# A change to a kernel

A Trainium2 kernel in Tile for eight cores. Each change is traced through the code before it is run; then its result is given, and at the end why.

## The inputs

From the reference program:

~~~python
kernel_name = 'mk_prb_d1_jaxref_r8_b21353'
~~~

The reference program's inputs, by name, type and shape, before any split over the cores:

~~~text
L0_attn_x: bfloat16 [1, 1024, 256]
L0_attn_Wqkv: bfloat16 [256, 768]
L0_attn_Wproj: bfloat16 [256, 256]
L0_attn_lambda_q1: bfloat16 [8]
L0_attn_lambda_k1: bfloat16 [8]
L0_attn_lambda_q2: bfloat16 [8]
L0_attn_lambda_k2: bfloat16 [8]
L0_ffn_w_gating: bfloat16 [2, 256, 1024]
L0_ffn_w_linear: bfloat16 [1024, 256]
~~~

## The kernel

This version passes the check below.

~~~python
import math
import concourse.bass as bass
from concourse import mybir
BF = mybir.dt.bfloat16
F32 = mybir.dt.float32
U16 = mybir.dt.uint16
U32 = mybir.dt.uint32
ACT = mybir.ActivationFunctionType
OP = mybir.AluOpType
AX = mybir.AxisListType
LAMBDA_INIT = 0.8 - 0.6 * math.exp(-0.3 * (2 - 1))
EPS = 1e-5
ALL8 = ("core_a", "core_b", "hbm")
C_GELU = math.sqrt(2.0 / math.pi)
TMIN = 2.0 ** -6
def input_shard_spec():
    return {
        "L0_attn_x": (None, ALL8, None),
        "L0_ffn_w_gating": (None, None, ALL8),
        "L0_ffn_w_linear": (ALL8, None),
    }
def kernel(tc, ins, outs):
    nc = tc.nc
    x = ins["L0_attn_x"]
    wqkv = ins["L0_attn_Wqkv"]
    wproj = ins["L0_attn_Wproj"]
    wg = ins["L0_ffn_w_gating"]
    wl = ins["L0_ffn_w_linear"]
    out = outs[0]
    with (
        tc.sbuf_pool(name="cst", bufs=1) as cp,
        tc.sbuf_pool(name="wrk", bufs=3) as wp,
        tc.psum_pool(name="ps", bufs=2) as pp,
    ):
        pid = nc.gpsimd.partition_id()
        x_sb = cp.tile([128, 256], BF, name="x_sb")
        nc.sync.dma_start(out=x_sb[:], in_=x[0])
        wcat = cp.tile([128, 768], BF, name="wcat")
        nc.sync.dma_start(
            out=wcat[:, 0:512].rearrange("p (g t f) -> p g t f", g=2, t=2),
            in_=wg.rearrange("g (t p) f -> p g t f", p=128),
        )
        nc.sync.dma_start(out=wcat[:, 512:768], in_=wl[:, :])
        wqkv_sb = cp.tile([128, 2, 768], BF, name="wqkv_sb")
        nc.scalar.dma_start(out=wqkv_sb[:], in_=wqkv.rearrange("(t p) f -> p t f", p=128))
        lam_sb = cp.tile([128, 4, 8], BF, name="lam_sb")
        for i, nm in enumerate(["L0_attn_lambda_q1", "L0_attn_lambda_q2", "L0_attn_lambda_k1", "L0_attn_lambda_k2"]):
            nc.gpsimd.dma_start(out=lam_sb[:, i, :], in_=ins[nm][:].partition_broadcast(128))
        wproj_sb = cp.tile([128, 2, 256], BF, name="wproj_sb")
        nc.scalar.dma_start(out=wproj_sb[:], in_=wproj.rearrange("(t p) f -> p t f", p=128))
        ident = cp.tile([128, 128], BF, name="ident")
        nc.gpsimd.memset(ident[:], 0.0)
        nc.gpsimd.affine_select(out=ident[:], in_=ident[:], compare_op=OP.not_equal, fill=1.0,
                                base=0, pattern=[[-1, 128]], channel_multiplier=1)
        nhalf = cp.tile([128, 16], F32, name="nhalf")
        nc.gpsimd.memset(nhalf[:], -0.5)
        v_sb = cp.tile([128, 8, 2, 17], BF, name="v_sb")
        nc.vector.memset(v_sb[:], 1.0)
        wq_pad = cp.tile([128, 2, 4, 32], BF, name="wq_pad")
        wk_pad = cp.tile([128, 2, 4, 32], BF, name="wk_pad")
        nc.vector.memset(wq_pad[:], 0.0)
        nc.vector.memset(wk_pad[:], 0.0)
        wv = cp.tile([128, 2, 32], BF, name="wv")
        every_x = cp.tile([128, 8, 256], BF, name="every_x")
        wall = cp.tile([128, 8, 768], BF, name="wall")
        groups = [[0, 1, 2, 3], [4, 5, 6], [7]]
        dall = [cp.tile([128, len(g), 8, 32], BF, name=f"dall{i}") for i, g in enumerate(groups)]
        every_y = cp.tile([128, 8, 256], BF, name="every_y")
        def quant(dst, src, n, tag, eng=nc.vector):
            e = wp.tile([128, n], U16, name=tag + "e", bufs=1)
            eng.tensor_scalar(out=e[:], in0=src.bitcast(U16), scalar1=0x7F80, scalar2=None, op0=OP.bitwise_and)
            m = wp.tile([128, n], BF, name=tag + "m", bufs=1)
            eng.tensor_scalar(out=m[:], in0=e[:].bitcast(BF), scalar1=TMIN, scalar2=24.0, op0=OP.max, op1=OP.mult)
            s = wp.tile([128, n], BF, name=tag + "s", bufs=1)
            eng.tensor_tensor(out=s[:], in0=src, in1=m[:], op=OP.add)
            eng.tensor_tensor(out=dst, in0=s[:], in1=m[:], op=OP.subtract)
        with tc.collective(
            replica_groups=[list(range(8))],
            shared_outs=[every_x[:], wall[:], every_y[:]] + [d[:] for d in dall],
            sems=3 + len(groups),
        ) as cc:
            sems = cc.sems
            st = cp.tile([128, 6], F32, name="st")
            nc.vector.bn_stats(out=st[:], in_=x_sb[:])
            mv = cp.tile([128, 2], F32, name="mv")
            nc.vector.bn_aggr(out=mv[:], in_=st[:])
            ve = cp.tile([128, 1], F32, name="ve")
            nc.vector.tensor_scalar(out=ve[:], in0=mv[:, 1:2], scalar1=EPS, scalar2=None, op0=OP.add)
            rstd = cp.tile([128, 1], F32, name="rstd")
            nc.gpsimd.tensor_tensor(out=rstd[:], in0=ve[:], in1=nhalf[:, 0:1], op=OP.pow)
            xn = cp.tile([128, 256], F32, name="xn")
            nc.vector.tensor_scalar(out=xn[:], in0=x_sb[:], scalar1=mv[:, 0:1], scalar2=rstd[:],
                                    op0=OP.subtract, op1=OP.mult)
            xnb = cp.tile([128, 256], BF, name="xnb")
            nc.vector.tensor_copy(out=xnb[:], in_=xn[:])
            pt = pp.tile([128, 2, 128], BF, name="pt", tag="mi")
            for t in range(2):
                nc.tensor.transpose(out=pt[:, t, :], in_=xnb[:, t * 128:(t + 1) * 128], identity=ident[:])
            xnT = cp.tile([128, 256], BF, name="xnT")
            nc.vector.tensor_copy(out=xnT[:], in_=pt[:].rearrange("p a b -> p (a b)"))
            cc.remote_dma_broadcast_einops(every_x[:], xnT[:], remote_sem=sems[0], repeat="R p f -> S p R f")
            wq8 = cp.tile([128, 768], BF, name="wq8")
            quant(wq8[:], wcat[:], 768, "wq")
            cc.remote_dma_broadcast_einops(wall[:], wq8[:], remote_sem=sems[1], repeat="R p f -> S p R f")
            for dst, base in ((wq_pad, 0), (wk_pad, 128)):
                for t in range(2):
                    nc.gpsimd.tensor_copy(
                        out=dst[:, :, 2 * t:2 * t + 2, 0:8],
                        in_=wqkv_sb[:, :, bass.ds(pid * 16 + (base + 256 * t), 16)].rearrange("p k (h d) -> p k h d", h=2),
                    )
            nc.gpsimd.tensor_copy(out=wv[:], in_=wqkv_sb[:, :, bass.ds(pid * 32 + 512, 32)])
            xe = cp.tile([128, 256], U32, name="xe")
            nc.vector.tensor_scalar(out=xe[:], in0=xn[:].bitcast(U32), scalar1=0x7F800000, scalar2=None, op0=OP.bitwise_and)
            xm = cp.tile([128, 256], F32, name="xm")
            nc.vector.tensor_scalar(out=xm[:], in0=xe[:].bitcast(F32), scalar1=TMIN, scalar2=24.0, op0=OP.max, op1=OP.mult)
            xs = cp.tile([128, 256], BF, name="xs")
            nc.vector.tensor_tensor(out=xs[:], in0=xn[:], in1=xm[:], op=OP.add)
            xq = cp.tile([128, 256], BF, name="xq")
            nc.vector.tensor_tensor(out=xq[:], in0=xs[:], in1=xm[:], op=OP.subtract)
            pt2 = pp.tile([128, 2, 128], BF, name="pt2", tag="mi")
            for t in range(2):
                nc.tensor.transpose(out=pt2[:, t, :], in_=xq[:, t * 128:(t + 1) * 128], identity=ident[:])
            xqT = cp.tile([128, 2, 128], BF, name="xqT")
            nc.vector.tensor_copy(out=xqT[:], in_=pt2[:])
            lp = cp.tile([128, 2, 8], F32, name="lp")
            nc.vector.tensor_tensor(out=lp[:], in0=lam_sb[:, 0:2, :], in1=lam_sb[:, 2:4, :], op=OP.mult)
            ls = cp.tile([128, 2], F32, name="ls")
            nc.vector.reduce_sum(out=ls[:], in_=lp[:], axis=AX.X)
            le = cp.tile([128, 2], F32, name="le")
            nc.scalar.activation(out=le[:], in_=ls[:], func=ACT.Exp)
            nlam = cp.tile([128, 1], F32, name="nlam")
            nc.vector.tensor_tensor(out=nlam[:], in0=le[:, 1:2], in1=le[:, 0:1], op=OP.subtract)
            nc.vector.tensor_scalar(out=nlam[:], in0=nlam[:], scalar1=-LAMBDA_INIT, scalar2=None, op0=OP.add)
            cc.wait_inc(sems[0], 16, acquire=[every_x[:]])
            qT = cp.tile([128, 1024], BF, name="qT")
            kT = cp.tile([128, 1024], BF, name="kT")
            ex = every_x[:].rearrange("p r (t f) -> p r t f", t=2)
            for (r0, r1) in ((0, 2), (2, 4), (4, 8)):
                n = (r1 - r0) * 128
                ps = pp.tile([128, 2, 512], F32, name="ps", tag="S")
                for qk, w in enumerate((wq_pad, wk_pad)):
                    for t in range(2):
                        nc.tensor.matmul(ps[:, qk, 0:n], lhsT=w[:, t].rearrange("p a b -> p (a b)"),
                                         rhs=ex[:, r0:r1, t, :], start=(t == 0), stop=(t == 1))
                nc.scalar.copy(out=qT[:, r0 * 128:r1 * 128], in_=ps[:, 0, 0:n])
                nc.vector.tensor_copy(out=kT[:, r0 * 128:r1 * 128], in_=ps[:, 1, 0:n])
                pv = pp.tile([128, 4, 32], F32, name="pv", tag="mi")
                for r in range(r0, r1):
                    for t in range(2):
                        nc.tensor.matmul(pv[:, r - r0, :], lhsT=ex[:, r, t, :], rhs=wv[:, t, :],
                                         start=(t == 0), stop=(t == 1))
                nc.vector.tensor_copy(out=v_sb[:, r0:r1, :, 0:16],
                                      in_=pv[:, 0:r1 - r0, :].rearrange("p r (h d) -> p r h d", h=2))
            blocks = [(i, j) for i in range(8) for j in [i] + list(range(i))]
            acc = {}
            first = {}
            def emit_group(gi):
                g = groups[gi]
                n = len(g)
                a = acc[gi]
                rec = wp.tile([128, n * 4], F32, name="rec", tag="rec", bufs=2)
                nc.vector.reciprocal(out=rec[:], in_=a[:, 0:n * 4, 16])
                A = wp.tile([128, n * 4, 16], F32, name="A", tag="A", bufs=2)
                nc.vector.tensor_tensor(out=A[:], in0=a[:, 0:n * 4, 0:16],
                                        in1=rec[:].unsqueeze(2).to_broadcast([128, n * 4, 16]), op=OP.mult)
                Av = A[:].rearrange("p (n t h) d -> p n t (h d)", n=n, t=2)
                df = wp.tile([128, n * 2, 16], F32, name="df", tag="df", bufs=2)
                nc.vector.scalar_tensor_tensor(out=df[:].rearrange("p (n h) d -> p n (h d)", n=n), in0=Av[:, :, 1, :],
                                               scalar=nlam[:], in1=Av[:, :, 0, :], op0=OP.mult, op1=OP.add)
                sq = wp.tile([128, n * 2, 16], F32, name="sq", tag="sq", bufs=2)
                nc.vector.tensor_tensor(out=sq[:], in0=df[:], in1=df[:], op=OP.mult)
                ss = wp.tile([128, n * 2], F32, name="ss", tag="ss", bufs=2)
                nc.vector.reduce_sum(out=ss[:], in_=sq[:], axis=AX.X)
                k = 1.0 / (1.0 - LAMBDA_INIT) ** 2
                nc.vector.tensor_scalar(out=ss[:], in0=ss[:], scalar1=k / 16.0, scalar2=k * EPS, op0=OP.mult, op1=OP.add)
                rr = wp.tile([128, n * 2], F32, name="rr", tag="rr", bufs=2)
                nc.gpsimd.tensor_tensor(out=rr[:], in0=ss[:], in1=nhalf[:, 0:n * 2], op=OP.pow)
                dn = wp.tile([128, n * 32], BF, name="dn", tag=f"dn{gi}", bufs=1)
                nc.vector.tensor_tensor(out=dn[:].rearrange("p (m d) -> p m d", d=16), in0=df[:],
                                        in1=rr[:].unsqueeze(2).to_broadcast([128, n * 2, 16]), op=OP.mult)
                cc.remote_dma_broadcast_einops(dall[gi][:], dn[:].rearrange("p (n f) -> p n f", n=n), remote_sem=sems[3 + gi],
                                               repeat="R p n f -> S p n R f")
            def attn_units(lo, hi):
                for u in range(lo, hi):
                    blk = blocks[u * 4:(u + 1) * 4]
                    for p in range(2):
                        su = pp.tile([128, 2, 4, 128], F32, name="su", tag="S")
                        for bi, (i, j) in enumerate(blk):
                            for h in range(2):
                                r = 32 * (2 * p + h)
                                nc.tensor.matmul(su[:, h, bi, :], lhsT=kT[r:r + 8, j * 128:(j + 1) * 128],
                                                 rhs=qT[r:r + 8, i * 128:(i + 1) * 128], start=True, stop=True)
                        pr = wp.tile([128, 2, 4, 128], BF, name="pr", tag="pr", bufs=4)
                        nc.scalar.activation(out=pr[:], in_=su[:], func=ACT.Exp, scale=1.0 / math.sqrt(8.0))
                        for bi, (i, j) in enumerate(blk):
                            if i == j:
                                nc.gpsimd.affine_select(out=pr[:, :, bi, :], in_=pr[:, :, bi, :], compare_op=OP.is_ge,
                                                        fill=0.0, base=0, pattern=[[0, 2], [1, 128]], channel_multiplier=-1)
                        for bi, (i, j) in enumerate(blk):
                            gi = [k for k, g in enumerate(groups) if i in g][0]
                            if gi not in acc:
                                acc[gi] = pp.tile([128, 28, 17], F32, name="acc", tag="acc")
                            for h in range(2):
                                m = (i - groups[gi][0]) * 4 + 2 * p + h
                                nc.tensor.matmul(acc[gi][:, m, :], lhsT=pr[:, h, bi, :], rhs=v_sb[:, j, h, :],
                                                 start=(gi not in first), stop=(j == max(i - 1, 0)),
                                                 skip_group_check=True)
                                first[gi] = True
                    for gi, g in enumerate(groups):
                        if blk and any(b == (g[-1], max(g[-1] - 1, 0)) for b in blk):
                            emit_group(gi)
            attn_units(0, 5)
            cc.wait_inc(sems[1], 16, acquire=[wall[:]])
            gu = cp.tile([128, 2, 8, 128], BF, name="gu")
            for c in range(4):
                pg = pp.tile([128, 2, 2, 128], F32, name="pg", tag="mi")
                for hh in range(2):
                    for g in range(2):
                        for t in range(2):
                            nc.tensor.matmul(pg[:, g, hh, :],
                                             lhsT=wall[:, 2 * c + hh, (g * 2 + t) * 128:(g * 2 + t + 1) * 128],
                                             rhs=xqT[:, t, :], start=(t == 0), stop=(t == 1))
                nc.vector.tensor_copy(out=gu[:, :, 2 * c:2 * c + 2, :], in_=pg[:])
            gg = gu[:, 0].rearrange("p a b -> p (a b)")
            uu = gu[:, 1].rearrange("p a b -> p (a b)")
            act = cp.tile([128, 1024], BF, name="act")
            actq = cp.tile([128, 1024], BF, name="actq")
            s1 = cp.tile([128, 1024], F32, name="s1")
            nc.gpsimd.tensor_tensor(out=s1[:], in0=gg, in1=gg, op=OP.mult)
            nc.vector.tensor_scalar(out=s1[:], in0=s1[:], scalar1=0.044715, scalar2=1.0, op0=OP.mult, op1=OP.add)
            s2 = cp.tile([128, 1024], F32, name="s2")
            nc.vector.tensor_tensor(out=s2[:], in0=s1[:], in1=gg, op=OP.mult)
            th = cp.tile([128, 1024], F32, name="th")
            nc.scalar.activation(out=th[:], in_=s2[:], func=ACT.Tanh, scale=C_GELU)
            ge = cp.tile([128, 1024], BF, name="ge")
            nc.vector.scalar_tensor_tensor(out=ge[:], in0=th[:], scalar=1.0, in1=gg, op0=OP.add, op1=OP.mult)
            nc.vector.scalar_tensor_tensor(out=act[:], in0=ge[:], scalar=0.5, in1=uu, op0=OP.mult, op1=OP.mult)
            quant(actq[:], act[:], 1024, "aq")
            po = pp.tile([128, 256], F32, name="po", tag="mi")
            for k in range(8):
                nc.tensor.matmul(po[:], lhsT=actq[:, k * 128:(k + 1) * 128], rhs=wall[:, k, 512:768],
                                 start=(k == 0), stop=(k == 7))
            ff = cp.tile([128, 256], BF, name="ff")
            nc.vector.tensor_copy(out=ff[:], in_=po[:])
            yy = cp.tile([128, 256], BF, name="yy")
            nc.vector.tensor_tensor(out=yy[:], in0=ff[:], in1=x_sb[:], op=OP.add)
            cc.remote_dma_broadcast_einops(every_y[:], yy[:], remote_sem=sems[2], repeat="R p f -> S p R f")
            attn_units(5, 9)
            cc.wait_inc(sems[2], 16, acquire=[every_y[:]])
            for gi, g in enumerate(groups):
                cc.wait_inc(sems[3 + gi], 16, acquire=[dall[gi][:]])
                for ii, i in enumerate(g):
                    pd = pp.tile([128, 2, 128], BF, name="pd", tag="mi")
                    for t in range(2):
                        nc.tensor.transpose(out=pd[:, t, :], in_=dall[gi][:, ii, 4 * t:4 * t + 4, :].rearrange("p a b -> p (a b)"),
                                            identity=ident[:])
                    dT = wp.tile([128, 2, 128], BF, name="dT", tag="dT", bufs=2)
                    nc.vector.tensor_copy(out=dT[:], in_=pd[:])
                    pf = pp.tile([128, 256], F32, name="pf", tag="mi")
                    for t in range(2):
                        nc.tensor.matmul(pf[:], lhsT=dT[:, t, :], rhs=wproj_sb[:, t, :], start=(t == 0), stop=(t == 1))
                    fo = wp.tile([128, 256], BF, name="fo", tag="fo", bufs=3)
                    nc.vector.tensor_tensor(out=fo[:], in0=pf[:], in1=every_y[:, i, :], op=OP.add)
                    nc.sync.dma_start(out=out[0, i * 128:(i + 1) * 128, :], in_=fo[:])
~~~

## The check

Each version is built for the chip and then run in the instruction-level simulator with its race detector on. The run must end, and the outputs must be finite and agree with the reference within bounds. A version can fail by a data race, a semaphore race, a deadlock, NaN or inf, wrong values, a read of memory that it has not written, or a refusal by the build. The simulator fills memory that was never written with NaN and refuses most reads of bytes that still belong to an earlier tile. Tile gives a tile its slot at its first write; tiles of one tag take their slots in the order in which the code first writes them, while other ready work may be reordered; a deadlock over slots is found when the kernel is built.

## Change 1, to the kernel above

~~~diff
--- before.py
+++ after.py
@@ -45,7 +45,7 @@
         nc.scalar.dma_start(out=wqkv_sb[:], in_=wqkv.rearrange("(t p) f -> p t f", p=128))
         lam_sb = cp.tile([128, 4, 8], BF, name="lam_sb")
         for i, nm in enumerate(["L0_attn_lambda_q1", "L0_attn_lambda_q2", "L0_attn_lambda_k1", "L0_attn_lambda_k2"]):
-            nc.gpsimd.dma_start(out=lam_sb[:, i, :], in_=ins[nm][:].partition_broadcast(128))
+            nc.sync.dma_start(out=lam_sb[:, i, :], in_=ins[nm][:].partition_broadcast(128))
         wproj_sb = cp.tile([128, 2, 256], BF, name="wproj_sb")
         nc.scalar.dma_start(out=wproj_sb[:], in_=wproj.rearrange("(t p) f -> p t f", p=128))
         ident = cp.tile([128, 128], BF, name="ident")
@@ -64,44 +64,41 @@
         every_x = cp.tile([128, 8, 256], BF, name="every_x")
         wall = cp.tile([128, 8, 768], BF, name="wall")
         groups = [[0, 1, 2, 3], [4, 5, 6], [7]]
+        steps = [1, 2, 3, 4, 4, 4, 4, 4, 4, 4, 2]
         dall = [cp.tile([128, len(g), 8, 32], BF, name=f"dall{i}") for i, g in enumerate(groups)]
         every_y = cp.tile([128, 8, 256], BF, name="every_y")
-        def quant(dst, src, n, tag, eng=nc.vector):
-            e = wp.tile([128, n], U16, name=tag + "e", bufs=1)
-            eng.tensor_scalar(out=e[:], in0=src.bitcast(U16), scalar1=0x7F80, scalar2=None, op0=OP.bitwise_and)
-            m = wp.tile([128, n], BF, name=tag + "m", bufs=1)
-            eng.tensor_scalar(out=m[:], in0=e[:].bitcast(BF), scalar1=TMIN, scalar2=24.0, op0=OP.max, op1=OP.mult)
-            s = wp.tile([128, n], BF, name=tag + "s", bufs=1)
-            eng.tensor_tensor(out=s[:], in0=src, in1=m[:], op=OP.add)
-            eng.tensor_tensor(out=dst, in0=s[:], in1=m[:], op=OP.subtract)
-        with tc.collective(
-            replica_groups=[list(range(8))],
-            shared_outs=[every_x[:], wall[:], every_y[:]] + [d[:] for d in dall],
-            sems=3 + len(groups),
-        ) as cc:
+        SC = 1.0 / math.sqrt(8.0)
+        KR = 1.0 / (1.0 - LAMBDA_INIT) ** 2
+        with (
+            tc.collective(
+                replica_groups=[list(range(8))],
+                shared_outs=[every_x[:], wall[:], every_y[:]] + [d[:] for d in dall],
+                sems=3 + len(groups),
+            ) as cc,
+            tc.manual_schedule(),
+        ):
             sems = cc.sems
+            V = nc.vector
             st = cp.tile([128, 6], F32, name="st")
-            nc.vector.bn_stats(out=st[:], in_=x_sb[:])
+            V.bn_stats(out=st[:], in_=x_sb[:])
             mv = cp.tile([128, 2], F32, name="mv")
-            nc.vector.bn_aggr(out=mv[:], in_=st[:])
+            V.bn_aggr(out=mv[:], in_=st[:])
             ve = cp.tile([128, 1], F32, name="ve")
-            nc.vector.tensor_scalar(out=ve[:], in0=mv[:, 1:2], scalar1=EPS, scalar2=None, op0=OP.add)
+            V.tensor_scalar(out=ve[:], in0=mv[:, 1:2], scalar1=EPS, scalar2=None, op0=OP.add)
             rstd = cp.tile([128, 1], F32, name="rstd")
             nc.gpsimd.tensor_tensor(out=rstd[:], in0=ve[:], in1=nhalf[:, 0:1], op=OP.pow)
-            xn = cp.tile([128, 256], F32, name="xn")
-            nc.vector.tensor_scalar(out=xn[:], in0=x_sb[:], scalar1=mv[:, 0:1], scalar2=rstd[:],
-                                    op0=OP.subtract, op1=OP.mult)
             xnb = cp.tile([128, 256], BF, name="xnb")
-            nc.vector.tensor_copy(out=xnb[:], in_=xn[:])
-            pt = pp.tile([128, 2, 128], BF, name="pt", tag="mi")
+            V.tensor_scalar(out=xnb[:], in0=x_sb[:], scalar1=mv[:, 0:1], scalar2=rstd[:],
+                            op0=OP.subtract, op1=OP.mult)
+            pt = pp.tile([128, 2, 128], BF, name="pt", tag="A", bufs=1)
             for t in range(2):
                 nc.tensor.transpose(out=pt[:, t, :], in_=xnb[:, t * 128:(t + 1) * 128], identity=ident[:])
+            xn = cp.tile([128, 256], F32, name="xn")
+            V.tensor_scalar(out=xn[:], in0=x_sb[:], scalar1=mv[:, 0:1], scalar2=rstd[:],
+                            op0=OP.subtract, op1=OP.mult)
             xnT = cp.tile([128, 256], BF, name="xnT")
-            nc.vector.tensor_copy(out=xnT[:], in_=pt[:].rearrange("p a b -> p (a b)"))
+            V.tensor_copy(out=xnT[:], in_=pt[:].rearrange("p a b -> p (a b)"))
             cc.remote_dma_broadcast_einops(every_x[:], xnT[:], remote_sem=sems[0], repeat="R p f -> S p R f")
-            wq8 = cp.tile([128, 768], BF, name="wq8")
-            quant(wq8[:], wcat[:], 768, "wq")
-            cc.remote_dma_broadcast_einops(wall[:], wq8[:], remote_sem=sems[1], repeat="R p f -> S p R f")
             for dst, base in ((wq_pad, 0), (wk_pad, 128)):
                 for t in range(2):
                     nc.gpsimd.tensor_copy(
@@ -109,156 +106,249 @@
                         in_=wqkv_sb[:, :, bass.ds(pid * 16 + (base + 256 * t), 16)].rearrange("p k (h d) -> p k h d", h=2),
                     )
             nc.gpsimd.tensor_copy(out=wv[:], in_=wqkv_sb[:, :, bass.ds(pid * 32 + 512, 32)])
+            wqe = cp.tile([128, 768], U16, name="wqe")
+            wqm = cp.tile([128, 768], BF, name="wqm")
+            wqs = cp.tile([128, 768], BF, name="wqs")
+            wq8 = cp.tile([128, 768], BF, name="wq8")
             xe = cp.tile([128, 256], U32, name="xe")
-            nc.vector.tensor_scalar(out=xe[:], in0=xn[:].bitcast(U32), scalar1=0x7F800000, scalar2=None, op0=OP.bitwise_and)
             xm = cp.tile([128, 256], F32, name="xm")
-            nc.vector.tensor_scalar(out=xm[:], in0=xe[:].bitcast(F32), scalar1=TMIN, scalar2=24.0, op0=OP.max, op1=OP.mult)
             xs = cp.tile([128, 256], BF, name="xs")
-            nc.vector.tensor_tensor(out=xs[:], in0=xn[:], in1=xm[:], op=OP.add)
             xq = cp.tile([128, 256], BF, name="xq")
-            nc.vector.tensor_tensor(out=xq[:], in0=xs[:], in1=xm[:], op=OP.subtract)
-            pt2 = pp.tile([128, 2, 128], BF, name="pt2", tag="mi")
+            lp = cp.tile([128, 2, 8], F32, name="lp")
+            ls = cp.tile([128, 2], F32, name="ls")
+            le = cp.tile([128, 2], F32, name="le")
+            nlam = cp.tile([128, 1], F32, name="nlam")
+            V.tensor_scalar(out=wqe[:], in0=wcat[:].bitcast(U16), scalar1=0x7F80, scalar2=None, op0=OP.bitwise_and)
+            V.tensor_scalar(out=xe[:], in0=xn[:].bitcast(U32), scalar1=0x7F800000, scalar2=None, op0=OP.bitwise_and)
+            V.tensor_scalar(out=wqm[:], in0=wqe[:].bitcast(BF), scalar1=TMIN, scalar2=24.0, op0=OP.max, op1=OP.mult)
+            V.tensor_scalar(out=xm[:], in0=xe[:].bitcast(F32), scalar1=TMIN, scalar2=24.0, op0=OP.max, op1=OP.mult)
+            V.tensor_tensor(out=wqs[:], in0=wcat[:], in1=wqm[:], op=OP.add)
+            V.tensor_tensor(out=xs[:], in0=xn[:], in1=xm[:], op=OP.add)
+            V.tensor_tensor(out=wq8[:], in0=wqs[:], in1=wqm[:], op=OP.subtract)
+            cc.remote_dma_broadcast_einops(wall[:], wq8[:], remote_sem=sems[1], repeat="R p f -> S p R f")
+            V.tensor_tensor(out=xq[:], in0=xs[:], in1=xm[:], op=OP.subtract)
+            V.tensor_tensor(out=lp[:], in0=lam_sb[:, 0:2, :], in1=lam_sb[:, 2:4, :], op=OP.mult)
+            pt2 = pp.tile([128, 2, 128], BF, name="pt2", tag="A", bufs=1)
             for t in range(2):
                 nc.tensor.transpose(out=pt2[:, t, :], in_=xq[:, t * 128:(t + 1) * 128], identity=ident[:])
+            V.reduce_sum(out=ls[:], in_=lp[:], axis=AX.X)
+            nc.scalar.activation(out=le[:], in_=ls[:], func=ACT.Exp)
             xqT = cp.tile([128, 2, 128], BF, name="xqT")
-            nc.vector.tensor_copy(out=xqT[:], in_=pt2[:])
-            lp = cp.tile([128, 2, 8], F32, name="lp")
-            nc.vector.tensor_tensor(out=lp[:], in0=lam_sb[:, 0:2, :], in1=lam_sb[:, 2:4, :], op=OP.mult)
-            ls = cp.tile([128, 2], F32, name="ls")
-            nc.vector.reduce_sum(out=ls[:], in_=lp[:], axis=AX.X)
-            le = cp.tile([128, 2], F32, name="le")
-            nc.scalar.activation(out=le[:], in_=ls[:], func=ACT.Exp)
-            nlam = cp.tile([128, 1], F32, name="nlam")
-            nc.vector.tensor_tensor(out=nlam[:], in0=le[:, 1:2], in1=le[:, 0:1], op=OP.subtract)
-            nc.vector.tensor_scalar(out=nlam[:], in0=nlam[:], scalar1=-LAMBDA_INIT, scalar2=None, op0=OP.add)
+            V.tensor_copy(out=xqT[:], in_=pt2[:])
+            V.tensor_tensor(out=nlam[:], in0=le[:, 1:2], in1=le[:, 0:1], op=OP.subtract)
+            V.tensor_scalar(out=nlam[:], in0=nlam[:], scalar1=-LAMBDA_INIT, scalar2=None, op0=OP.add)
             cc.wait_inc(sems[0], 16, acquire=[every_x[:]])
             qT = cp.tile([128, 1024], BF, name="qT")
             kT = cp.tile([128, 1024], BF, name="kT")
             ex = every_x[:].rearrange("p r (t f) -> p r t f", t=2)
-            for (r0, r1) in ((0, 2), (2, 4), (4, 8)):
+            def qk_proj(r0, r1, on_act):
                 n = (r1 - r0) * 128
-                ps = pp.tile([128, 2, 512], F32, name="ps", tag="S")
+                ps = pp.tile([128, 2, 256], F32, name="ps", tag="B", bufs=1)
                 for qk, w in enumerate((wq_pad, wk_pad)):
                     for t in range(2):
                         nc.tensor.matmul(ps[:, qk, 0:n], lhsT=w[:, t].rearrange("p a b -> p (a b)"),
                                          rhs=ex[:, r0:r1, t, :], start=(t == 0), stop=(t == 1))
-                nc.scalar.copy(out=qT[:, r0 * 128:r1 * 128], in_=ps[:, 0, 0:n])
-                nc.vector.tensor_copy(out=kT[:, r0 * 128:r1 * 128], in_=ps[:, 1, 0:n])
-                pv = pp.tile([128, 4, 32], F32, name="pv", tag="mi")
-                for r in range(r0, r1):
+                if on_act:
+                    nc.scalar.copy(out=qT[:, r0 * 128:r1 * 128], in_=ps[:, 0, 0:n])
+                else:
+                    V.tensor_copy(out=qT[:, r0 * 128:r1 * 128], in_=ps[:, 0, 0:n])
+                V.tensor_copy(out=kT[:, r0 * 128:r1 * 128], in_=ps[:, 1, 0:n])
+            def v_proj():
+                pv = pp.tile([128, 8, 32], F32, name="pv", tag="A", bufs=1)
+                for r in range(8):
                     for t in range(2):
-                        nc.tensor.matmul(pv[:, r - r0, :], lhsT=ex[:, r, t, :], rhs=wv[:, t, :],
+                        nc.tensor.matmul(pv[:, r, :], lhsT=ex[:, r, t, :], rhs=wv[:, t, :],
                                          start=(t == 0), stop=(t == 1))
-                nc.vector.tensor_copy(out=v_sb[:, r0:r1, :, 0:16],
-                                      in_=pv[:, 0:r1 - r0, :].rearrange("p r (h d) -> p r h d", h=2))
+                V.tensor_copy(out=v_sb[:, :, :, 0:16], in_=pv[:].rearrange("p r (h d) -> p r h d", h=2))
             blocks = [(i, j) for i in range(8) for j in [i] + list(range(i))]
+            cuts = [0]
+            for n in steps:
+                cuts.append(cuts[-1] + n)
+            assert cuts[-1] == len(blocks)
             acc = {}
             first = {}
-            def emit_group(gi):
+            prs = {}
+            gof = {i: gi for gi, g in enumerate(groups) for i in g}
+            def scores(k):
+                blk = blocks[cuts[k]:cuts[k + 1]]
+                sus = [pp.tile([128, 2, 4, 128], F32, name="su", tag="S", bufs=3) for _ in range(2)]
+                for bi, (i, j) in enumerate(blk):
+                    for p in range(2):
+                        for h in range(2):
+                            r = 32 * (2 * p + h)
+                            nc.tensor.matmul(sus[p][:, h, bi, :], lhsT=kT[r:r + 8, j * 128:(j + 1) * 128],
+                                             rhs=qT[r:r + 8, i * 128:(i + 1) * 128], start=True, stop=True)
+                prs[k] = []
+                for p in range(2):
+                    nb = len(blk)
+                    pr = wp.tile([128, 2, 4, 128], BF, name="pr", tag="pr", bufs=6)
+                    nc.scalar.activation(out=pr[:, :, 0:nb, :], in_=sus[p][:, :, 0:nb, :], func=ACT.Exp, scale=SC)
+                    for bi, (i, j) in enumerate(blk):
+                        if i == j:
+                            nc.gpsimd.affine_select(out=pr[:, :, bi, :], in_=pr[:, :, bi, :], compare_op=OP.is_ge,
+                                                    fill=0.0, base=0, pattern=[[0, 2], [1, 128]], channel_multiplier=-1)
+                    prs[k].append(pr)
+            def values(k, p):
+                blk = blocks[cuts[k]:cuts[k + 1]]
+                for bi, (i, j) in enumerate(blk):
+                    gi = gof[i]
+                    if gi not in acc:
+                        acc[gi] = pp.tile([128, 28, 17], F32, name="acc", tag="A", bufs=1)
+                    for h in range(2):
+                        m = (i - groups[gi][0]) * 4 + 2 * p + h
+                        nc.tensor.matmul(acc[gi][:, m, :], lhsT=prs[k][p][:, h, bi, :], rhs=v_sb[:, j, h, :],
+                                         start=(gi not in first), stop=(j == max(i - 1, 0)), skip_group_check=True)
+                        first[gi] = True
+            def normalise(gi):
                 g = groups[gi]
                 n = len(g)
                 a = acc[gi]
                 rec = wp.tile([128, n * 4], F32, name="rec", tag="rec", bufs=2)
-                nc.vector.reciprocal(out=rec[:], in_=a[:, 0:n * 4, 16])
+                V.reciprocal(out=rec[:], in_=a[:, 0:n * 4, 16])
                 A = wp.tile([128, n * 4, 16], F32, name="A", tag="A", bufs=2)
-                nc.vector.tensor_tensor(out=A[:], in0=a[:, 0:n * 4, 0:16],
-                                        in1=rec[:].unsqueeze(2).to_broadcast([128, n * 4, 16]), op=OP.mult)
+                V.tensor_tensor(out=A[:], in0=a[:, 0:n * 4, 0:16],
+                                in1=rec[:].unsqueeze(2).to_broadcast([128, n * 4, 16]), op=OP.mult)
                 Av = A[:].rearrange("p (n t h) d -> p n t (h d)", n=n, t=2)
                 df = wp.tile([128, n * 2, 16], F32, name="df", tag="df", bufs=2)
-                nc.vector.scalar_tensor_tensor(out=df[:].rearrange("p (n h) d -> p n (h d)", n=n), in0=Av[:, :, 1, :],
-                                               scalar=nlam[:], in1=Av[:, :, 0, :], op0=OP.mult, op1=OP.add)
+                V.scalar_tensor_tensor(out=df[:].rearrange("p (n h) d -> p n (h d)", n=n), in0=Av[:, :, 1, :],
+                                       scalar=nlam[:], in1=Av[:, :, 0, :], op0=OP.mult, op1=OP.add)
                 sq = wp.tile([128, n * 2, 16], F32, name="sq", tag="sq", bufs=2)
-                nc.vector.tensor_tensor(out=sq[:], in0=df[:], in1=df[:], op=OP.mult)
+                V.tensor_tensor(out=sq[:], in0=df[:], in1=df[:], op=OP.mult)
                 ss = wp.tile([128, n * 2], F32, name="ss", tag="ss", bufs=2)
-                nc.vector.reduce_sum(out=ss[:], in_=sq[:], axis=AX.X)
-                k = 1.0 / (1.0 - LAMBDA_INIT) ** 2
-                nc.vector.tensor_scalar(out=ss[:], in0=ss[:], scalar1=k / 16.0, scalar2=k * EPS, op0=OP.mult, op1=OP.add)
+                V.reduce_sum(out=ss[:], in_=sq[:], axis=AX.X)
+                V.tensor_scalar(out=ss[:], in0=ss[:], scalar1=KR / 16.0, scalar2=KR * EPS, op0=OP.mult, op1=OP.add)
                 rr = wp.tile([128, n * 2], F32, name="rr", tag="rr", bufs=2)
                 nc.gpsimd.tensor_tensor(out=rr[:], in0=ss[:], in1=nhalf[:, 0:n * 2], op=OP.pow)
+                return df, rr
+            def send(gi, df, rr):
+                n = len(groups[gi])
                 dn = wp.tile([128, n * 32], BF, name="dn", tag=f"dn{gi}", bufs=1)
-                nc.vector.tensor_tensor(out=dn[:].rearrange("p (m d) -> p m d", d=16), in0=df[:],
-                                        in1=rr[:].unsqueeze(2).to_broadcast([128, n * 2, 16]), op=OP.mult)
+                V.tensor_tensor(out=dn[:].rearrange("p (m d) -> p m d", d=16), in0=df[:],
+                                in1=rr[:].unsqueeze(2).to_broadcast([128, n * 2, 16]), op=OP.mult)
                 cc.remote_dma_broadcast_einops(dall[gi][:], dn[:].rearrange("p (n f) -> p n f", n=n), remote_sem=sems[3 + gi],
                                                repeat="R p n f -> S p n R f")
-            def attn_units(lo, hi):
-                for u in range(lo, hi):
-                    blk = blocks[u * 4:(u + 1) * 4]
-                    for p in range(2):
-                        su = pp.tile([128, 2, 4, 128], F32, name="su", tag="S")
-                        for bi, (i, j) in enumerate(blk):
-                            for h in range(2):
-                                r = 32 * (2 * p + h)
-                                nc.tensor.matmul(su[:, h, bi, :], lhsT=kT[r:r + 8, j * 128:(j + 1) * 128],
-                                                 rhs=qT[r:r + 8, i * 128:(i + 1) * 128], start=True, stop=True)
-                        pr = wp.tile([128, 2, 4, 128], BF, name="pr", tag="pr", bufs=4)
-                        nc.scalar.activation(out=pr[:], in_=su[:], func=ACT.Exp, scale=1.0 / math.sqrt(8.0))
-                        for bi, (i, j) in enumerate(blk):
-                            if i == j:
-                                nc.gpsimd.affine_select(out=pr[:, :, bi, :], in_=pr[:, :, bi, :], compare_op=OP.is_ge,
-                                                        fill=0.0, base=0, pattern=[[0, 2], [1, 128]], channel_multiplier=-1)
-                        for bi, (i, j) in enumerate(blk):
-                            gi = [k for k, g in enumerate(groups) if i in g][0]
-                            if gi not in acc:
-                                acc[gi] = pp.tile([128, 28, 17], F32, name="acc", tag="acc")
-                            for h in range(2):
-                                m = (i - groups[gi][0]) * 4 + 2 * p + h
-                                nc.tensor.matmul(acc[gi][:, m, :], lhsT=pr[:, h, bi, :], rhs=v_sb[:, j, h, :],
-                                                 start=(gi not in first), stop=(j == max(i - 1, 0)),
-                                                 skip_group_check=True)
-                                first[gi] = True
-                    for gi, g in enumerate(groups):
-                        if blk and any(b == (g[-1], max(g[-1] - 1, 0)) for b in blk):
-                            emit_group(gi)
-            attn_units(0, 5)
-            cc.wait_inc(sems[1], 16, acquire=[wall[:]])
             gu = cp.tile([128, 2, 8, 128], BF, name="gu")
-            for c in range(4):
-                pg = pp.tile([128, 2, 2, 128], F32, name="pg", tag="mi")
+            act = cp.tile([128, 1024], BF, name="act")
+            actq = cp.tile([128, 1024], BF, name="actq")
+            s1 = cp.tile([128, 1024], F32, name="s1")
+            s2 = cp.tile([128, 1024], F32, name="s2")
+            th = cp.tile([128, 1024], F32, name="th")
+            ge = cp.tile([128, 1024], BF, name="ge")
+            ae = cp.tile([128, 1024], U16, name="ae")
+            am = cp.tile([128, 1024], BF, name="am")
+            asm = cp.tile([128, 1024], BF, name="asm")
+            def ffn_up(c):
+                pg = pp.tile([128, 2, 2, 128], F32, name="pg", tag="B", bufs=1)
                 for hh in range(2):
                     for g in range(2):
                         for t in range(2):
                             nc.tensor.matmul(pg[:, g, hh, :],
                                              lhsT=wall[:, 2 * c + hh, (g * 2 + t) * 128:(g * 2 + t + 1) * 128],
                                              rhs=xqT[:, t, :], start=(t == 0), stop=(t == 1))
-                nc.vector.tensor_copy(out=gu[:, :, 2 * c:2 * c + 2, :], in_=pg[:])
-            gg = gu[:, 0].rearrange("p a b -> p (a b)")
-            uu = gu[:, 1].rearrange("p a b -> p (a b)")
-            act = cp.tile([128, 1024], BF, name="act")
-            actq = cp.tile([128, 1024], BF, name="actq")
-            s1 = cp.tile([128, 1024], F32, name="s1")
-            nc.gpsimd.tensor_tensor(out=s1[:], in0=gg, in1=gg, op=OP.mult)
-            nc.vector.tensor_scalar(out=s1[:], in0=s1[:], scalar1=0.044715, scalar2=1.0, op0=OP.mult, op1=OP.add)
-            s2 = cp.tile([128, 1024], F32, name="s2")
-            nc.vector.tensor_tensor(out=s2[:], in0=s1[:], in1=gg, op=OP.mult)
-            th = cp.tile([128, 1024], F32, name="th")
-            nc.scalar.activation(out=th[:], in_=s2[:], func=ACT.Tanh, scale=C_GELU)
-            ge = cp.tile([128, 1024], BF, name="ge")
-            nc.vector.scalar_tensor_tensor(out=ge[:], in0=th[:], scalar=1.0, in1=gg, op0=OP.add, op1=OP.mult)
-            nc.vector.scalar_tensor_tensor(out=act[:], in0=ge[:], scalar=0.5, in1=uu, op0=OP.mult, op1=OP.mult)
-            quant(actq[:], act[:], 1024, "aq")
-            po = pp.tile([128, 256], F32, name="po", tag="mi")
-            for k in range(8):
-                nc.tensor.matmul(po[:], lhsT=actq[:, k * 128:(k + 1) * 128], rhs=wall[:, k, 512:768],
-                                 start=(k == 0), stop=(k == 7))
-            ff = cp.tile([128, 256], BF, name="ff")
-            nc.vector.tensor_copy(out=ff[:], in_=po[:])
-            yy = cp.tile([128, 256], BF, name="yy")
-            nc.vector.tensor_tensor(out=yy[:], in0=ff[:], in1=x_sb[:], op=OP.add)
-            cc.remote_dma_broadcast_einops(every_y[:], yy[:], remote_sem=sems[2], repeat="R p f -> S p R f")
-            attn_units(5, 9)
+                V.tensor_copy(out=gu[:, :, 2 * c:2 * c + 2, :], in_=pg[:])
+            def ffn_gelu_a(f):
+                sl = slice(f * 512, (f + 1) * 512)
+                gg = gu[:, 0].rearrange("p a b -> p (a b)")[:, sl]
+                V.tensor_tensor(out=s1[:, sl], in0=gg, in1=gg, op=OP.mult)
+                V.tensor_scalar(out=s1[:, sl], in0=s1[:, sl], scalar1=0.044715, scalar2=1.0, op0=OP.mult, op1=OP.add)
+                V.tensor_tensor(out=s2[:, sl], in0=s1[:, sl], in1=gg, op=OP.mult)
+                nc.scalar.activation(out=th[:, sl], in_=s2[:, sl], func=ACT.Tanh, scale=C_GELU)
+            def ffn_gelu_b(f):
+                sl = slice(f * 512, (f + 1) * 512)
+                gg = gu[:, 0].rearrange("p a b -> p (a b)")[:, sl]
+                uu = gu[:, 1].rearrange("p a b -> p (a b)")[:, sl]
+                V.scalar_tensor_tensor(out=ge[:, sl], in0=th[:, sl], scalar=1.0, in1=gg, op0=OP.add, op1=OP.mult)
+                V.scalar_tensor_tensor(out=act[:, sl], in0=ge[:, sl], scalar=0.5, in1=uu, op0=OP.mult, op1=OP.mult)
+                V.tensor_scalar(out=ae[:, sl], in0=act[:, sl].bitcast(U16), scalar1=0x7F80, scalar2=None, op0=OP.bitwise_and)
+                V.tensor_scalar(out=am[:, sl], in0=ae[:, sl].bitcast(BF), scalar1=TMIN, scalar2=24.0, op0=OP.max, op1=OP.mult)
+                V.tensor_tensor(out=asm[:, sl], in0=act[:, sl], in1=am[:, sl], op=OP.add)
+                V.tensor_tensor(out=actq[:, sl], in0=asm[:, sl], in1=am[:, sl], op=OP.subtract)
+            def ffn_down():
+                po = pp.tile([128, 256], F32, name="po", tag="B", bufs=1)
+                for k in range(8):
+                    nc.tensor.matmul(po[:], lhsT=actq[:, k * 128:(k + 1) * 128], rhs=wall[:, k, 512:768],
+                                     start=(k == 0), stop=(k == 7))
+                ff = cp.tile([128, 256], BF, name="ff")
+                V.tensor_copy(out=ff[:], in_=po[:])
+                yy = cp.tile([128, 256], BF, name="yy")
+                V.tensor_tensor(out=yy[:], in0=ff[:], in1=x_sb[:], op=OP.add)
+                cc.remote_dma_broadcast_einops(every_y[:], yy[:], remote_sem=sems[2], repeat="R p f -> S p R f")
+            def project(gi, ii, tag):
+                i = groups[gi][ii]
+                bufs = 3 if tag == "S" else 1
+                pd = pp.tile([128, 2, 128], BF, name="pd", tag=tag, bufs=bufs)
+                for t in range(2):
+                    nc.tensor.transpose(out=pd[:, t, :], in_=dall[gi][:, ii, 4 * t:4 * t + 4, :].rearrange("p a b -> p (a b)"),
+                                        identity=ident[:])
+                dT = wp.tile([128, 2, 128], BF, name="dT", tag="dT", bufs=2)
+                V.tensor_copy(out=dT[:], in_=pd[:])
+                pf = pp.tile([128, 256], F32, name="pf", tag=tag, bufs=bufs)
+                for t in range(2):
+                    nc.tensor.matmul(pf[:], lhsT=dT[:, t, :], rhs=wproj_sb[:, t, :], start=(t == 0), stop=(t == 1))
+                fo = wp.tile([128, 256], BF, name="fo", tag="fo", bufs=3)
+                V.tensor_tensor(out=fo[:], in0=pf[:], in1=every_y[:, i, :], op=OP.add)
+                nc.sync.dma_start(out=out[0, i * 128:(i + 1) * 128, :], in_=fo[:])
+            qk_proj(0, 1, True)
+            scores(0)
+            qk_proj(1, 2, True)
+            scores(1)
+            v_proj()
+            qk_proj(2, 4, False)
+            scores(2)
+            values(0, 0)
+            values(0, 1)
+            qk_proj(4, 6, False)
+            values(1, 0)
+            scores(3)
+            values(1, 1)
+            qk_proj(6, 8, False)
+            values(2, 0)
+            cc.wait_inc(sems[1], 16, acquire=[wall[:]])
+            scores(4)
+            values(2, 1)
+            values(3, 0)
+            ffn_up(0)
+            scores(5)
+            values(3, 1)
+            d0 = normalise(0)
+            values(4, 0)
+            ffn_up(1)
+            scores(6)
+            send(0, *d0)
+            values(4, 1)
+            values(5, 0)
+            ffn_gelu_a(0)
+            ffn_up(2)
+            scores(7)
+            ffn_gelu_b(0)
+            values(5, 1)
+            values(6, 0)
+            ffn_up(3)
+            scores(8)
+            ffn_gelu_a(1)
+            values(6, 1)
+            values(7, 0)
+            scores(9)
+            ffn_gelu_b(1)
+            values(7, 1)
+            values(8, 0)
+            ffn_down()
+            scores(10)
+            values(8, 1)
+            d1 = normalise(1)
+            values(9, 0)
+            values(9, 1)
+            send(1, *d1)
+            values(10, 0)
+            values(10, 1)
             cc.wait_inc(sems[2], 16, acquire=[every_y[:]])
-            for gi, g in enumerate(groups):
-                cc.wait_inc(sems[3 + gi], 16, acquire=[dall[gi][:]])
-                for ii, i in enumerate(g):
-                    pd = pp.tile([128, 2, 128], BF, name="pd", tag="mi")
-                    for t in range(2):
-                        nc.tensor.transpose(out=pd[:, t, :], in_=dall[gi][:, ii, 4 * t:4 * t + 4, :].rearrange("p a b -> p (a b)"),
-                                            identity=ident[:])
-                    dT = wp.tile([128, 2, 128], BF, name="dT", tag="dT", bufs=2)
-                    nc.vector.tensor_copy(out=dT[:], in_=pd[:])
-                    pf = pp.tile([128, 256], F32, name="pf", tag="mi")
-                    for t in range(2):
-                        nc.tensor.matmul(pf[:], lhsT=dT[:, t, :], rhs=wproj_sb[:, t, :], start=(t == 0), stop=(t == 1))
-                    fo = wp.tile([128, 256], BF, name="fo", tag="fo", bufs=3)
-                    nc.vector.tensor_tensor(out=fo[:], in0=pf[:], in1=every_y[:, i, :], op=OP.add)
-                    nc.sync.dma_start(out=out[0, i * 128:(i + 1) * 128, :], in_=fo[:])
+            cc.wait_inc(sems[3], 16, acquire=[dall[0][:]])
+            d2 = normalise(2)
+            for ii in range(4):
+                project(0, ii, "S")
+            send(2, *d2)
+            cc.wait_inc(sems[4], 16, acquire=[dall[1][:]])
+            for ii in range(3):
+                project(1, ii, "S")
+            cc.wait_inc(sems[5], 16, acquire=[dall[2][:]])
+            project(2, 0, "S")
~~~

### Trace

1. Hunks in order.
   - The lambda loads move from `nc.gpsimd.dma_start` to `nc.sync.dma_start` (`lam_sb`).
   - `steps` is added, `quant` removed, `SC`/`KR` added, and `tc.manual_schedule()` opened.
   - Layer norm: `xnb` is written straight from `x_sb`; `xn` is written after the transposes; `pt` moves to tag "A", bufs=1.
   - The weight quantisation is inlined with `wqe`, `wqm`, `wqs`; `pt2` goes to tag "A".
   - `qk_proj` uses tag "B", bufs=1; `v_proj` has one `pv` for eight ranks, tag "A".
   - `scores`/`values` replace `attn_units`: `su` on tag "S" bufs=3, `pr` bufs=6, `acc` on tag "A" bufs=1 (it was its own tag with 2).
   - `normalise`/`send` split `emit_group`; the feed-forward is split, with `pg` and `po` on "B"; `project` uses "S".
   - A written call order replaces the loops; the waits on sems[0..5] stay.

2. Lambda loads. BF16 DRAM to BF16 SBUF, a plain broadcast copy with no cast, accumulate or transpose. The Trainium skill's DMA page ties casting and accumulating to GpSimd and gives a simple load to Sync, so the SP queue is legal. The reader `V.tensor_tensor(out=lp[:], ...)` is an ordinary Tile dependency.

3. PSUM total. "A": the largest tile is `acc`, 28*17*4 = 1904 bytes, so one bank. "B": `ps` is 2*256*4 = 2048, `pg` is 2*2*128*4 = 2048, one bank. "S": `su` is 2*4*128*4 = 4096, two banks, times 3 = 6. The total is 8 banks, exactly what the PSUM page of the Trainium skill gives per partition. Space fits, but "A" holds a single slot shared by `pt`, `pt2`, `pv`, `acc[0]`, `acc[1]` and `acc[2]`.

4. Layer norm and quantisation. `xnb` has the same operands as `xn` and rounds to BF on output; `xn` is written before `xe` reads it. `wqe`, `wqm`, `wqs`, `wq8` are each written before being read, and `wall` is sent after `wq8`. `pt` is read by `V.tensor_copy(out=xnT[:], ...)`, before `pt2` is written on PE. No cycle: that copy precedes the `pt2` transposes in the code and waits only on `pt`.

5. `qk_proj` slots. The calls (0,1), (1,2), (2,4), (4,6), (6,8) take n = 128, 128, 256, 256, 256, within `ps` width 256. Does `scores(k)` read unwritten `qT`/`kT`? Step 0 is (0,0) and needs rank 0; step 1 needs ranks up to 1; step 2, blocks 3..5, needs rank 2, after `qk_proj(2, 4, False)`; step 3 needs rank 3; step 4, i = 4, comes after (4,6). Steps 5 on are after (6,8). Closed. `v_proj()` precedes `values(0, 0)`, and `pv` is drained to `v_sb` before `acc[0]` takes slot A.

6. `su` and `pr`. Each step writes two `su`, h=0 in one bank and h=1 in the next (2048 bytes each), so the four row tiles r = 0, 32, 64, 96 land in four different banks; no two row tiles share one. Three slots against two per step: the second tile of step 1 waits for the exp of `sus[0]` of step 0, which depends only on earlier matmuls. `pr` has 6 slots: steps 0, 1, 2 fill them, and step 3 comes after `values(0, 0)` and `values(0, 1)`. Step 4 comes after `values(1, 1)`, and step 5 after `values(2, 1)`. Closed by those lines. The exp now covers only `0:nb`, so no unwritten columns are read.

7. Cuts by hand. `steps` sums to 36: cuts are 0, 1, 3, 6, 10, 14, 18, 22, 26, 30, 34, 36. `blocks` has 1, 2, 3, 4, 5, 6, 7, 8 entries for i = 0..7, so i=4 starts at 10, i=5 at 15, i=6 at 21, i=7 at 28. Group 0 is blocks 0..9, exactly steps 0..3. Group 1 is blocks 10..27. Group 2 is blocks 28..35.

8. First handover of slot A. `values(3, 1)` makes the last write to `acc[0]`, `normalise(0)` reads it twice (`V.reciprocal`, `V.tensor_tensor` into `A`), and `values(4, 0)` is the first to touch `acc[1]`. The reads need only earlier work, so `acc[0]` releases and `acc[1]` proceeds. The cut at 10 falls on the group boundary.

9. Second handover. Does a cut also fall on 28? No: step 8 is blocks 26..29, two of i=6 and two of i=7. Inside `values(8, 0)`, bi = 0, 1 write `acc[1]` with p=0. At bi = 2, gi = 2 is not in `acc`, so `acc[gi] = pp.tile([128, 28, 17], F32, name="acc", tag="A", bufs=1)` runs, and the next matmul is the first write of `acc[2]`. It needs the only slot of tag "A", held by `acc[1]`.

10. When does `acc[1]` release? Its accessors after that point are the bi = 0, 1 matmuls of `values(8, 1)` and the reads in `d1 = normalise(1)`. The code order is `values(8, 0)`, `ffn_down()`, `scores(10)`, `values(8, 1)`, `d1 = normalise(1)`. So the PE stream has the `acc[2]` matmul first, waiting for the slot; the `acc[1]` matmuls for p=1 stand behind it; `normalise(1)` waits for those; and the release waits for `normalise(1)`. That is a cycle.

11. Could scheduling dissolve it? If PE work could be freely reordered, the p=1 matmuls of `acc[1]` could move ahead: they write another tile, and their `pr` comes from `scores(8)`, already issued. However the version opens `tc.manual_schedule()`, whose name and the hand-interleaved calls indicate that each engine's written order is kept. The body of that context is not printed, so this rests on that reading. In the former version `acc` had its own tag with two slots, so the overlap of two groups was covered; here one slot serves all.

12. Remaining places. `ffn_up` writes `gu` halves 0 and 1 for c = 0, 1 before `ffn_gelu_a(0)`, and c = 2, 3 before `ffn_gelu_a(1)`. `ffn_down` follows both `ffn_gelu_b`. `V.tensor_tensor(out=s1[:, sl], in0=gg, in1=gg, ...)` reads SBUF on VectorE, legal. `wall` is acquired with sems[1] before `ffn_up(0)`; `every_y` and `dall` are acquired before each `project`. Each core sends group 0 before its wait on sems[3], group 1 before sems[4], and group 2 before sems[5], so no cross-core cycle arises. `project` takes two slots of "S" in turn, and each is drained by a V instruction.

13. Weighing. The data paths, operands and semaphores close. The one fault is slot A at block 28: `acc[2]` is first written while `acc[1]` still has later writes and reads in the code. With the written order held, the wait never ends, and slot deadlocks are found at the build. The bank total of exactly 8 produces no refusal. The forecast is a deadlock over tag "A" at `values(8, 0)`.

Verdict before the run: it deadlocks (chance of passing: 5 in 100).

### Result

The version deadlocked.

~~~text
concourse.bass_interp.DeadlockException: Deadlock detected!
Tile acc_663 (needed by I-664, InstMatmult from kernel.py::199) is waiting for a slot of tag 'A' of pool 'ps' (bufs=1); all of that tag's slots are held by acc_449.
If the tiles on a line above must be live at the same time, raise bufs= for their tag or give some of them another tag.
Core 0, ins I-665, InstMatmult from kernel.py::199 deadlocked waiting for instruction I-664, InstMatmult from kernel.py::199 to start in instruction I-665
Core 0, ins I-666, InstMatmult from kernel.py::199 deadlocked waiting for instruction I-664, InstMatmult from kernel.py::199 to start in instruction I-666
Core 0, ins I-669, InstMatmult from kernel.py::269 deadlocked waiting for instruction I-667, InstMatmult from kernel.py::199 to start in instruction I-669
Core 0, ins I-670, InstMatmult from kernel.py::269 deadlocked waiting for instruction I-669, InstMatmult from kernel.py::269 to start in instruction I-670
Core 0, ins I-671, InstMatmult from kernel.py::269 deadlocked waiting for instruction I-670, InstMatmult from kernel.py::269 to start in instruction I-671
Core 0, ins I-673, InstMatmult from kernel.py::269 deadlocked waiting for instruction I-672, InstMatmult from kernels/tile_own_0
~~~

## Trying a fix

Steps 9 and 10 hold: `acc_663` is `acc[2]`, `acc_449` is `acc[1]`, and I-664 is the bi = 2 matmul of `values(8, 0)`. `ffn_down` (line 269) queues behind it. The message is cut after I-672. A cut at 28 lets `normalise(1)` finish first, with no ninth bank.

~~~diff
--- before.py
+++ after.py
@@ -65,5 +65,5 @@
         wall = cp.tile([128, 8, 768], BF, name="wall")
         groups = [[0, 1, 2, 3], [4, 5, 6], [7]]
-        steps = [1, 2, 3, 4, 4, 4, 4, 4, 4, 4, 2]
+        steps = [1, 2, 3, 4, 4, 4, 4, 4, 2, 4, 4]
         dall = [cp.tile([128, len(g), 8, 32], BF, name=f"dall{i}") for i, g in enumerate(groups)]
         every_y = cp.tile([128, 8, 256], BF, name="every_y")
~~~

Cuts become 26, 28, 32, 36 at the end, still 36 blocks in eleven steps. Step 8 holds only i = 6, and `acc[2]` starts in `values(9, 0)`, after `normalise(1)`. The 8 banks and the order of the `su` and `pr` slots are unchanged; the exp covers only `0:nb`, so two blocks in step 8 are fine. The remaining risk is a race or wrong values in the later code that the deadlock hid. Chance of passing: 88 in 100.

The patched version passed the check.

The run confirms that moving the cut to 28 removes the slot deadlock and that no further fault stops the check; the patched version was not run on a chip. The patch removes the fault itself and adds no line that waits. It gives up only the old sizes: step 8 shrinks to two blocks and step 10 grows to four. The handover at block 10 already falls on a cut, so no other place needs mending.

## Why change 1 failed

The deciding rule comes from the message: a tile needs a free slot of its tag, and tag "A" has `bufs=1`. With TensorE's written order kept, all matmuls of one accumulator therefore have to stand before the first matmul of the next, and its reads on VectorE must not depend on TensorE work that stands behind that matmul. The earlier kernel gave `acc` its own tag with the pool's two slots, so a unit could span two groups.

On a chip. The build stops while the instructions are being ordered, so no program exists and nothing reaches a chip.

The trace in hindsight. Steps 9 and 10 decided it. The recounted cuts, 1904 bytes for `acc` and eight banks hold.

Step 11 rested on a reading of `tc.manual_schedule()`, whose body is not printed; the line in which I-669, a matmul of `ffn_down()` into another tile, waits for I-667 of `values(8, 0)` to start supports that reading.

The failing run did not test step 12's claims on the semaphores and the feed-forward. The patched version keeps all those lines and the whole call order, differs only in `steps`, and passed, so the check bears them out.

To carry over. When accumulators of successive groups share a one-slot tag and work is cut into steps under a written order, check at each group boundary that no write or read of the older accumulator stands behind, or depends on work that stands behind, the first write of the newer one.
